# Ordering of the start-up fills and the LSTM bias rows on the vector engine

A Trainium2 kernel in raw Bass, reviewed for correctness before it was run.

## The reference

~~~python
import numpy as np
import jax
import jax.numpy as jnp
def _softmax(x, axis=-1):
    return jax.nn.softmax(x, axis=axis)
def _gelu(x):
    return jax.nn.gelu(x, approximate=True)
def _silu(x):
    return jax.nn.silu(x)
def _sigmoid(x):
    return jax.nn.sigmoid(x)
def _layernorm(x, axis=-1, eps=1e-05):
    m = jnp.mean(x, axis=axis, keepdims=True)
    v = jnp.var(x, axis=axis, keepdims=True)
    return (x - m) / jnp.sqrt(v + eps)
def _scatter_add(tgt, idx, src, axis=0):
    return tgt.at[idx].add(src)
def _segment_sum(src, seg, n):
    return jax.ops.segment_sum(src, seg, n)
kernel_name = 'mk_cond_resid_d2_seqx_r2_fb6e60'
def setup_inputs(seed: int=0):
    np.random.seed(seed)
    _w = jnp.asarray
    def _rec_inputs():
        import jax
        import jax.numpy as jnp
        _rk = jax.random.key(seed)
        x = -0.000125 + 0.9999 * jax.random.normal(jax.random.fold_in(_rk, 1), (8, 512, 512), jnp.float32)
        _lenS = 512 - jax.random.randint(jax.random.fold_in(_rk, 7), (8,), 0, max(1, 512 // 4) + 1, jnp.int32)
        _lenS2 = 512 - jax.random.randint(jax.random.fold_in(_rk, 8), (8,), 0, max(1, 512 // 4) + 1, jnp.int32)
        cond_1024 = -0.00493535 + 1.00056 * jax.random.normal(jax.random.fold_in(_rk, 11), (8, 512), jnp.float32)
        return (x, cond_1024)
    x, cond_1024 = _rec_inputs()
    def _L0_cond_setup():
        import jax, jax.numpy as jnp
        import numpy as np
        N, T, D, H = (64, 256, 512, 512)
        def lstm_scan(x, h0, Wx, Wh, b):
            xW = jnp.einsum('ntd,dg->ntg', x, Wx) + b
            Hdim = h0.shape[1]
            c0 = jnp.zeros_like(h0)
            def step(carry, xw_t):
                prev_h, prev_c = carry
                a = xw_t + prev_h @ Wh
                i = jax.nn.sigmoid(a[:, :Hdim])
                f = jax.nn.sigmoid(a[:, Hdim:2 * Hdim])
                o = jax.nn.sigmoid(a[:, 2 * Hdim:3 * Hdim])
                g = jnp.tanh(a[:, 3 * Hdim:])
                next_c = f * prev_c + i * g
                next_h = o * jnp.tanh(next_c)
                return ((next_h, next_c), next_h)
            _, hs = jax.lax.scan(step, (h0, c0), jnp.swapaxes(xW, 0, 1))
            return jnp.swapaxes(hs, 0, 1)
        key = jax.random.key(seed)
        k1, k2, k3, k4 = jax.random.split(key, 4)
        x = jax.random.normal(k1, (N, T, D), dtype=jnp.float32)
        h0 = jax.random.normal(k2, (N, H), dtype=jnp.float32)
        Wx = jax.random.normal(k3, (D, 4 * H), dtype=jnp.float32) / np.sqrt(D)
        Wh = jax.random.normal(k4, (H, 4 * H), dtype=jnp.float32) / np.sqrt(H)
        b = jnp.zeros((4 * H,), dtype=jnp.float32)
        return {'x': x, 'h0': h0, 'Wx': Wx, 'Wh': Wh, 'b': b}
    _L0_cond_all = _L0_cond_setup()
    _L0_cond_in = {k: v for k, v in _L0_cond_all.items() if k in ('Wx', 'Wh', 'b')}
    del _L0_cond_all
    def _L1_cond_setup():
        import jax, jax.numpy as jnp
        import numpy as np
        key = jax.random.key(seed)
        ks = jax.random.split(key, 8)
        B, L, D, N, K = (4, 2048, 512, 64, 4)
        return {'x': jax.random.normal(ks[0], (B, L, D), dtype=jnp.float32), 'conv_w': jax.random.normal(ks[1], (K, 1, D), dtype=jnp.float32) * 0.1, 'conv_b': jnp.zeros((D,), dtype=jnp.float32), 'Wp': jax.random.normal(ks[2], (D, 2 * N), dtype=jnp.float32) * (1.0 / np.sqrt(D)), 'bp': jnp.zeros((2 * N,), dtype=jnp.float32), 'Ws': jax.random.normal(ks[3], (D, N), dtype=jnp.float32) * (1.0 / np.sqrt(D)), 'bs': jnp.zeros((N,), dtype=jnp.float32), 'A_log': jax.random.normal(ks[4], (N,), dtype=jnp.float32) * 0.02, 'dt_log': jax.random.normal(ks[5], (N,), dtype=jnp.float32) * 0.02, 'Wo': jax.random.normal(ks[6], (N, D), dtype=jnp.float32) * (1.0 / np.sqrt(N)), 'bo': jnp.zeros((D,), dtype=jnp.float32)}
    _L1_cond_all = _L1_cond_setup()
    _L1_cond_in = {k: v for k, v in _L1_cond_all.items() if k in ('conv_b', 'Wp', 'bp', 'Ws', 'bs', 'A_log', 'dt_log', 'Wo', 'bo')}
    del _L1_cond_all
    return {'x': x, 'cond_1024': cond_1024, 'L0_cond_Wx': _L0_cond_in['Wx'], 'L0_cond_Wh': _L0_cond_in['Wh'], 'L0_cond_b': _L0_cond_in['b'], 'L1_cond_conv_b': _L1_cond_in['conv_b'], 'L1_cond_Wp': _L1_cond_in['Wp'], 'L1_cond_bp': _L1_cond_in['bp'], 'L1_cond_Ws': _L1_cond_in['Ws'], 'L1_cond_bs': _L1_cond_in['bs'], 'L1_cond_A_log': _L1_cond_in['A_log'], 'L1_cond_dt_log': _L1_cond_in['dt_log'], 'L1_cond_Wo': _L1_cond_in['Wo'], 'L1_cond_bo': _L1_cond_in['bo']}
def reference(x, cond_1024, L0_cond_Wx, L0_cond_Wh, L0_cond_b, L1_cond_conv_b, L1_cond_Wp, L1_cond_bp, L1_cond_Ws, L1_cond_bs, L1_cond_A_log, L1_cond_dt_log, L1_cond_Wo, L1_cond_bo):
    import jax
    import jax.numpy as jnp
    def _L0_cond_ref(x, h0, Wx, Wh, b):
        import jax, jax.numpy as jnp
        import numpy as np
        N, T, D, H = (64, 256, 512, 512)
        def lstm_scan(x, h0, Wx, Wh, b):
            xW = jnp.einsum('ntd,dg->ntg', x, Wx) + b
            Hdim = h0.shape[1]
            c0 = jnp.zeros_like(h0)
            def step(carry, xw_t):
                prev_h, prev_c = carry
                a = xw_t + prev_h @ Wh
                i = jax.nn.sigmoid(a[:, :Hdim])
                f = jax.nn.sigmoid(a[:, Hdim:2 * Hdim])
                o = jax.nn.sigmoid(a[:, 2 * Hdim:3 * Hdim])
                g = jnp.tanh(a[:, 3 * Hdim:])
                next_c = f * prev_c + i * g
                next_h = o * jnp.tanh(next_c)
                return ((next_h, next_c), next_h)
            _, hs = jax.lax.scan(step, (h0, c0), jnp.swapaxes(xW, 0, 1))
            return jnp.swapaxes(hs, 0, 1)
        return lstm_scan(x, h0, Wx, Wh, b)
    def _L1_cond_ref(x, conv_w, conv_b, Wp, bp, Ws, bs, A_log, dt_log, Wo, bo):
        import jax, jax.numpy as jnp
        import numpy as np
        B, L, D = x.shape
        K = conv_w.shape[0]
        N = Ws.shape[1]
        x_pad = jnp.pad(x, ((0, 0), (K - 1, 0), (0, 0)))
        conv = conv_b + sum((x_pad[:, k:k + L, :] * conv_w[k, 0] for k in range(K)))
        proj = conv @ Wp + bp
        B_t = jax.nn.softplus(proj[..., :N])
        C_t = jnp.tanh(proj[..., N:])
        u = x @ Ws + bs
        A = -jax.nn.softplus(A_log)
        dt = jax.nn.softplus(dt_log)
        decay = 1.0 + dt * A
        def step(state, inputs):
            u_t, b_t, c_t = inputs
            state = decay * state + dt * b_t * u_t
            return (state, c_t * state)
        init = jnp.zeros((B, N), dtype=x.dtype)
        xs = tuple((jnp.swapaxes(a, 0, 1) for a in (u, B_t, C_t)))
        _, ys = jax.lax.scan(step, init, xs, unroll=4)
        y = jnp.swapaxes(ys, 0, 1)
        return y @ Wo + bo
    x = x + _L0_cond_ref(x, cond_1024, L0_cond_Wx, L0_cond_Wh, L0_cond_b)
    x = x + _L1_cond_ref(x, cond_1024[:, None, :], L1_cond_conv_b, L1_cond_Wp, L1_cond_bp, L1_cond_Ws, L1_cond_bs, L1_cond_A_log, L1_cond_dt_log, L1_cond_Wo, L1_cond_bo)
    return x
_drawn_inputs = setup_inputs
def setup_inputs(seed=0):
    import zlib
    import numpy as np
    out = dict(_drawn_inputs(seed))
    spreads = {'L0_cond_b': (0.0, 0.1),
     'L1_cond_conv_b': (0.0, 0.1),
     'L1_cond_bp': (0.0, 0.1),
     'L1_cond_bs': (0.0, 0.1),
     'L1_cond_bo': (0.0, 0.1)}
    factors = {'L1_cond_A_log': 6.591, 'L1_cond_dt_log': 4.592}
    for name, (base, spread) in spreads.items():
        noise = np.random.default_rng([zlib.crc32(name.encode()), seed]).standard_normal(out[name].shape)
        drawn = base * np.exp(spread * noise) if base else spread * noise
        out[name] = jnp.asarray(drawn.astype(out[name].dtype))
    for name, factor in factors.items():
        out[name] = (out[name] * factor).astype(out[name].dtype)
    return out
~~~

## The kernel before

This version failed with a data race:

~~~text
RaceCondition: Single-core race (core 0)
WRITE(bhl) without proper synchronization with prior op WRITE(bhl) which is DVE instruction #9, but this WRITE is only synchronized with DVE instructions through #0.
Prior Instruction I-82922 : DVE Memset out=[dt.float32@bhl_set:[[2048, 33], [1, 2048]]] mode=Const constant=0 
Current Instruction I-82925 : DVE TensorCopy wait:S[s_bias]>=32 out=[dt.float32r@bhl_set:[[2048, 1], [1, 2048]]] in=[dt.float32@xs_set:[[2048, 1], [1, 2048]]]  update:S[s_bl]++1
~~~

Parts that the change does not touch are left out, as marked.

~~~python
import concourse.bass as bass
from concourse import mybir
from contextlib import ExitStack
def lstm_ssm_kernel(nc: bass.Bass, x, cond, Wx, Wh, b, conv_b, Wp, bp, Ws, bs, A_log, dt_log, Wo, bo, out):
    f32 = mybir.dt.float32
    f32r = mybir.dt.float32r
    f16 = mybir.dt.float16
    bf16 = mybir.dt.bfloat16
    i32 = mybir.dt.int32
    ALU = mybir.AluOpType
    ACT = mybir.ActivationFunctionType
    NB, T, D, H, G, N = 8, 512, 512, 512, 4, 64
    KC = D // 128
    TB = 32
    NBLK = T // TB
    COLS = NB * TB
    TAPS = 8
    HALO = (TAPS - 1) * NB
    ROW = HALO + COLS
    TT = TB // 2
    NG = T // TT
    SC = 4096.0
    XR = 4
    HS = 4
    SERIES = 7
    ctx = ExitStack()
    with ctx:
        def sb(name, shape, dt=f32):
            return ctx.enter_context(nc.sbuf_tensor(name, shape, dt))
        def bank(name):
            return ctx.enter_context(nc.psum_tensor(name, [128, 512], f32))
        def sem(name):
            return ctx.enter_context(nc.semaphore(name))
# ... lines 34 to 83 left out
        scratch = nc.dram_tensor("xw_rows", [2, KC, 128, 512], f32, kind="Internal").ap()
# ... lines 85 to 110 left out
        s_h = [sem(f"s_h{q}") for q in range(2)]
        s_max, s_scale, s_wlo, s_first, s_bl, s_hz = (sem(n) for n in ("s_max", "s_scale", "s_wlo", "s_first", "s_bl", "s_hz"))
        s_yadd, s_halo, s_conv = sem("s_yadd"), sem("s_halo"), sem("s_conv")
        s_wxh, s_wxl, s_xlow = sem("s_wxh"), sem("s_wxl"), sem("s_xlow")
# ... lines 115 to 137 left out
        LAST = NBLK - 2
        pieces = [(n, 0, TB) for n in range(NBLK - 1)] + [(NBLK - 1, a, e) for a, e in ((0, 16), (16, 32))]
        NP = len(pieces)
        pieces_of = {n: [i for i, p in enumerate(pieces) if p[0] == n] for n in range(NBLK)}
        MANY = (5, 7, 12)
        EARLY = 8
# ... lines 144 to 170 left out
        PAR = (6, 3)
# ... lines 172 to 209 left out
        END = slot + 1
# ... lines 211 to 323 left out
        def _(pe):
# ... lines 325 to 431 left out
            pe.wait_ge(s_max, KC + 2)
            pe.wait_ge(s_hz, 3)
            pe.matmul(pu[:, 0:128], ones[:, :].bitcast(f32), diag[:, :], start=True, stop=True).then_inc(s_top, 1)
            pe.wait_ge(s_bl, 3)
# ... lines 436 to 565 left out
                act_eng.activation(dst[:, 3, :, :], src[:, 3, :, :], ACT.Copy, scale=top[:, 7:8]).then_inc(s_whi, 1)
            for c in range(KC):
                x_rows(0, c)
            act_eng.wait_ge(s_bits, 1)
            for q in range(2):
                seeds(0, q)
            for t in range(END):
                if t < T:
                    gates(t, 0)
                    if t + 1 < T:
                        seeds(t + 1, 0)
                    gates(t, 1)
                    tanh_c(t, 0)
                    if t + 1 < T:
                        seeds(t + 1, 1)
                    tanh_c(t, 1)
                beside(t)
        @block.vector
        def _(dve):
            def x_low(g, part):
                m, i = g // 2, g % 2
                if part == 0:
                    dve.wait_ge(s_xev, g + 1)
                    if g >= 2:
                        dve.wait_ge(s_xmm, KC * (g - 1))
                ks = slice(2 * part, 2 * part + 2)
                ins = dve.tensor_tensor(xl[:, g % 2, ks, :], yt[:, m % XR, ks, HALO + 128 * i:HALO + 128 * i + 128],
                                        xh[:, g % 2, ks, :].bitcast(f32), ALU.subtract)
                if part:
                    ins.then_inc(s_xlow, 1)
            def w_split(c):
                dve.wait_ge(s_wx[c], 64)
                src = stage(c).rearrange("p k g n -> p (k g) n")
                hi = wxh[:, :, :].rearrange("p k (g c n) -> p (k g) c n", g=G, c=KC)[:, :, c, :]
                lo = wxl[:, :, :].rearrange("p k (g c n) -> p (k g) c n", g=G, c=KC)[:, :, c, :]
                dve.tensor_copy(hi, src).then_inc(s_wxh, 1)
                dve.wait_ge(s_wxh, c + 1)
                dve.tensor_tensor(lo, src, hi.bitcast(f32), ALU.subtract).then_inc(s_wxl, 1)
            def w_low(k):
                dve.wait_ge(s_whi, k + 1)
                for g in range(G):
                    ins = dve.scalar_tensor_tensor(
                        wlo[:, k, :, :].rearrange("p c (g u) -> p g c u", g=G)[:, g, :, :],
                        wst[:, k, :].rearrange("p (g c u) -> p g c u", g=G, u=32)[:, g, :, :],
                        top[:, 7:8] if g == 3 else scale[:, 0:1],
                        whi[:, k, :, :].rearrange("p c (g u) -> p g c u", g=G)[:, g, :, :], ALU.mult, ALU.subtract)
                ins.then_inc(s_wlo, 1)
            def open_(t, q):
                dve.wait_ge(s_rec[q], t + 1)
                dve.transpose(tr[q][:, :, :, :].rearrange("p g z b -> p (g z b)"),
                              rec[q][:, 128 * (t % 2):128 * (t % 2) + 128]).then_inc(s_tr[q], 1)
            def add(t, q):
                dve.wait_ge(s_tr[q], t + 1)
                dve.tensor_tensor(pre[q][:, :, :], tr[q][:, :, 0, :], tr[q][:, :, 1, :], ALU.add).then_inc(s_add[q], 1)
            def product(t, q):
                dve.wait_ge(s_tg[q], t + 1)
                dve.scalar_tensor_tensor(prod[q][:, :, :], act[q][:, 0:2, :], 1.0, act[q][:, 3:5, :],
                                         ALU.add, ALU.mult).then_inc(s_prod[q], 1)
            def cell(t, q):
                dve.wait_ge(s_prod[q], t + 1)
                dve.scalar_tensor_tensor(act[q][:, 4, :], prod[q][:, 1, :], 0.5, prod[q][:, 0, :],
                                         ALU.mult, ALU.add).then_inc(s_c[q], 1)
            def high(t, q):
                dve.wait_ge(s_tc[q], t + 1)
                dve.wait_ge(s_os[q], t + 1)
                dve.tensor_tensor(hb[t % 2][:, 2 * q:2 * q + 2, 16:24], osc[q][:, :].rearrange("p (c b) -> p c b", c=2),
                                  tc[q][:, :].rearrange("p (c b) -> p c b", c=2), ALU.mult).then_inc(s_hh[q], 1)
            def low(t, q):
                dve.wait_ge(s_hh[q], t + 1)
                dve.wait_ge(s_h32[q], t + 1)
                dve.tensor_tensor(hb[t % 2][:, 2 * q:2 * q + 2, 24:32], h32[:, 2 * q:2 * q + 2, t % HS, :],
                                  hb[t % 2][:, 2 * q:2 * q + 2, 16:24], ALU.subtract).then_inc(s_h[q], 1)
            def output(t):
                n = t // TB
                if t % TB == HS - 1:
                    dve.wait_ge(s_xlow, 2 * n + 2)
                at = HALO + NB * (t % TB - HS + 1)
                y = yt[:, n % XR, :, at:at + HS * NB]
                dve.scalar_tensor_tensor(y, h32[:, :, :, :].rearrange("p k s b -> p k (s b)"), 0.5 / SC, y,
                                         ALU.mult, ALU.add).then_inc(s_yadd, 1)
            def y_halo(n):
                if n == 0:
                    dve.memset(yt[:, 0, :, 0:HALO], 0.0).then_inc(s_halo, 1)
                    return
                dve.wait_ge(s_yadd, TB * n // HS)
                dve.tensor_copy(yt[:, n % XR, :, 0:HALO], yt[:, (n - 1) % XR, :, COLS:ROW]).then_inc(s_halo, 1)
            def conv(i, part, c, z):
                n, a, e, cols = span(i)
                lo, hi, taps = parts_of(i)[part]
                k = taps[z]
                cvv = cv[:, c, NB * (lo - a):NB * (hi - a)]
                src = yt[:, n % XR, c, NB * (lo + k):NB * (hi + k)]
                last = hi - 1 + k - (TAPS - 1)
                if last >= 0 and (z == 0 or part):
                    dve.wait_ge(s_yadd, (TB * n + last) // HS + 1)
                if z == 0:
                    dve.wait_ge(s_halo, n + 1)
                    if i:
                        dve.wait_ge(s_bcmm, i)
                    dve.tensor_scalar(cvv, src, cond_col(k, c), convb_col(c), ALU.mult, ALU.add).then_inc(s_conv, 1)
                else:
                    dve.wait_ge(s_conv, conv_count[i, c, part, z - 1])
                    dve.scalar_tensor_tensor(cvv, src, cond_col(k, c), cvv, ALU.mult, ALU.add).then_inc(s_conv, 1)
            def soft(key, name, z, cols):
                S = lambda a: a[:, 0:cols]
                if name == "den":
                    dve.wait_ge(s_ssig, key + 1)
                    dve.tensor_scalar(S(av), S(sg), -1.0, 2.0, ALU.mult, ALU.add).then_inc(s_den, 1)
                elif name == "rcp":
                    some = slice(z * cols // rcp_parts(key), (z + 1) * cols // rcp_parts(key))
                    dve.wait_ge(s_den, key + 1)
                    dve.reciprocal(acc[:, some], av[:, some]).then_inc(s_rcp, 1)
                elif name == "w":
                    dve.wait_ge(s_rcp, rcp_count[key])
                    dve.tensor_tensor(S(sg), S(sg), S(acc), ALU.mult).then_inc(s_w, 1)
                elif name == "w2":
                    dve.wait_ge(s_w, key + 1)
                    dve.tensor_tensor(S(w2), S(sg), S(sg), ALU.mult).then_inc(s_w2, 1)
                elif name == "top":
                    dve.wait_ge(s_w2, key + 1)
                    dve.tensor_scalar(S(acc), S(w2), 1.0 / (2 * SERIES + 1), None, ALU.mult).then_inc(s_ser, 1)
                elif name == "term":
                    i = SERIES - 1 - z
                    dve.wait_ge(s_ser, (SERIES + 1) * key + 1 + z)
                    dve.scalar_tensor_tensor(S(acc), S(acc), 1.0 / (2 * i + 1), S(w2) if i else S(sg),
                                             ALU.add, ALU.mult).then_inc(s_ser, 1)
                elif name == "sum":
                    dve.wait_ge(s_ser, (SERIES + 1) * (key + 1))
                    dve.wait_ge(s_pos, key + 1)
                    dve.scalar_tensor_tensor(S(sp), S(acc), 2.0, S(sp), ALU.mult, ALU.add).then_inc(s_sp, 1)
            def post(i, name, z):
                n, a, e, cols = span(i)
                if name == "drive":
                    dve.wait_ge(s_sp, i + 3)
                    dve.wait_ge(s_usb, i + 1)
                    dve.scalar_tensor_tensor(sp[:, 0:cols], sp[:, 0:cols], dtv[:, 0:1], us[:, 0:cols],
                                             ALU.mult, ALU.mult).then_inc(s_drive, 1)
                elif name == "scan":
                    if z == 0:
                        dve.wait_ge(s_drive, i + 1)
                    init = 0.0
                    if i:
                        before = pieces[i - 1][2] - pieces[i - 1][1]
                        init = st[:, (i - 1) % 2, before - 1, z:z + 1]
                    ins = dve.tensor_tensor_scan(st[:, i % 2, 0:e - a, z], dec[:, 0:e - a], sp[:, z:cols:NB], init,
                                                 ALU.mult, ALU.add)
                    if z == NB - 1:
                        ins.then_inc(s_scan, 1)
                elif name == "ys":
                    dve.wait_ge(s_scan, i + 1)
                    dve.wait_ge(s_ct, i + 1)
                    if n >= 2:
                        dve.wait_ge(s_omm, 2 * (n - 2) + 2)
                    dve.tensor_tensor(ys[0:N, n % 2, NB * a:NB * e], ct[:, 0:cols],
                                      st[:, i % 2, 0:e - a, :].rearrange("p t b -> p (t b)"),
                                      ALU.mult).then_inc(s_ys, 1)
                else:
                    soft(i + 2, name, z, cols)
            def param(j):
                key = 0 if j <= par_order.index("dtv") else 1
                name = par_order[j]
                if name == "dtv":
                    dve.wait_ge(s_sp, key + 1)
                    dve.tensor_copy(dtv[:, key:key + 1], sp[:, 0:1]).then_inc(s_dtv, 1)
                elif name == "decay":
                    dve.wait_ge(s_dtv, 2)
                    dve.tensor_tensor(decay[:, :], dtv[:, 0:1], dtv[:, 1:2], ALU.mult).then_inc(s_dec, 1)
                    dve.wait_ge(s_dec, 2)
                    dve.tensor_scalar(decay[:, :], decay[:, :], -1.0, 1.0, ALU.mult, ALU.add).then_inc(s_dec, 1)
                    dve.wait_ge(s_dec, 3)
                    dve.tensor_scalar(dec[:, :], dec[:, :], decay[:, 0:1], None, ALU.mult).then_inc(s_dec, 1)
                else:
                    z = par_order[:j].count(name) - key * (SERIES if name == "term" else 1)
                    soft(key, name, z, 1)
            def beside(t):
                if (t + 1) % TB == 0 and t + 1 < T:
                    y_halo((t + 1) // TB)
                for i in range(NP):
                    order = conv_order(i)
                    for lo, hi, first, rate in conv_when[i]:
                        for j in due(t, first, rate, hi - lo):
                            conv(i, *order[lo + j])
                    order = post_order(i)
                    for j in due(t, *post_when[i], len(order)):
                        post(i, order[j], order[:j].count(order[j]))
                for g in range(2, NG):
                    for part in range(2):
                        if ev_when(g) + 2 + part == t:
                            x_low(g, part)
                for j in due(t, *PAR, len(par_order)):
                    param(j)
            dve.memset(ys[N:N + 1, :, :], 1.0).then_inc(s_ones, 1)
            dve.memset(dec[:, :], 1.0).then_inc(s_dec, 1)
            for q in range(2):
                dve.memset(act[q][:, 4, :], 0.0).then_inc(s_c[q], 1)
                dve.memset(hb[q][:, :, :], 0.0)
                dve.memset(h0b[q][:, :, :], 0.0).then_inc(s_hz, 1)
            dve.memset(bhl[:, :].bitcast(f32), 0.0)
            dve.memset(ones[:, :].bitcast(f32), 1.0).then_inc(s_hz, 1)
            dve.wait_ge(s_bias, 32)
            brow = [xs[z:z + 1, :, :].rearrange("p c n -> p (c n)") for z in (0, 32)]
            for z in range(2):
                dve.tensor_copy(bhl[32 * z:32 * z + 1, :], brow[z]).then_inc(s_bl, 1)
            dve.wait_ge(s_bl, 2)
            dve.tensor_tensor(bhl[32:33, :], brow[1], bhl[32:33, :].bitcast(f32), ALU.subtract).then_inc(s_bl, 1)
            for g in range(2):
                for part in range(2):
                    x_low(g, part)
            dve.wait_ge(s_vt, 1)
            dve.tensor_copy(vecT[:, :], pbc[:, 0:52]).then_inc(s_vecT, 1)
            dve.wait_ge(s_st, 1)
            dve.tensor_copy(smT[:, :], po[0:N, 0:5]).then_inc(s_smT, 1)
            dve.wait_ge(s_vecT, 1)
            dve.tensor_scalar(h0f[:, 0, :, :], vecT[:, 20:52].rearrange("p (b c) -> p c b", c=KC), 2.0 * SC, None,
                              ALU.mult).then_inc(s_first, 1)
            dve.wait_ge(s_first, 1)
            dve.tensor_copy(h0b[0][:, :, 16:24], h0f[:, 0, :, :]).then_inc(s_first, 1)
            dve.wait_ge(s_first, 2)
            dve.tensor_tensor(h0f[:, 1, :, :], h0f[:, 0, :, :], h0b[0][:, :, 16:24], ALU.subtract).then_inc(s_first, 1)
            dve.wait_ge(s_first, 3)
            dve.tensor_copy(h0b[0][:, :, 24:32], h0f[:, 1, :, :]).then_inc(s_first, 1)
            dve.wait_ge(s_first, 4)
            dve.tensor_tensor(h0b[1][:, :, 16:24], h0f[:, 1, :, :], h0b[0][:, :, 24:32], ALU.subtract).then_inc(s_first, 1)
            dve.wait_ge(s_first, 5)
            for q in range(2):
                dve.sem_inc(s_h[q], 1)
            for k in range(KC):
                dve.wait_ge(s_wh[k], 16)
                dve.tensor_reduce(top[:, k:k + 1], wst[:, k, :], mybir.AxisListType.X, ALU.max,
                                  apply_absolute_value=True).then_inc(s_max, 1)
            dve.wait_ge(s_max, KC)
            dve.tensor_reduce(top[:, 4:5], top[:, 0:KC], mybir.AxisListType.X, ALU.max).then_inc(s_max, 1)
            dve.wait_ge(s_ident, 1)
            dve.wait_ge(s_max, KC + 1)
            dve.tensor_scalar(diag[:, :], ident[:, :], top[:, 4:5], None, ALU.mult).then_inc(s_max, 1)
            dve.wait_ge(s_top, 1)
            dve.tensor_reduce(top[:, 5:6], pu[:, 0:128], mybir.AxisListType.X, ALU.max).then_inc(s_max, 1)
            dve.wait_ge(s_max, KC + 3)
            dve.tensor_scalar(top[:, 6:7], top[:, 5:6], 2.0 ** -40, None, ALU.max).then_inc(s_max, 1)
            dve.wait_ge(s_max, KC + 4)
            dve.tensor_scalar(topi[:, 0:1], top[:, 6:7].bitcast(i32), 0x7F800000, None, ALU.bitwise_and).then_inc(s_max, 1)
            dve.wait_ge(s_max, KC + 5)
            dve.tensor_scalar(topi[:, 1:2], topi[:, 0:1], float(127 << 23), -1.0, ALU.subtract, ALU.mult).then_inc(s_max, 1)
            dve.wait_ge(s_max, KC + 6)
            dve.tensor_scalar(scale[:, 0:1].bitcast(i32), topi[:, 1:2], float(140 << 23), None, ALU.add).then_inc(s_max, 1)
            dve.wait_ge(s_max, KC + 7)
            dve.tensor_scalar(top[:, 7:8], scale[:, 0:1], 2.0, None, ALU.mult)
            dve.tensor_scalar(scale[:, 2:3], scale[:, 0:1], 2.0 * SC, None, ALU.mult)
            dve.tensor_scalar(scale[:, 3:4], scale[:, 0:1], 4.0 * SC, None, ALU.mult)
            dve.tensor_scalar(scale[:, 1:2], topi[:, 0:1].bitcast(f32), 2.0 ** -15 / SC, None, ALU.mult).then_inc(s_scale, 1)
            dve.wait_ge(s_scale, 1)
            for k in range(KC):
                w_split(k)
                w_low(k)
            y_halo(0)
            for t in range(END):
                if t < T:
                    open_(t, 0)
                    add(t, 0)
                    open_(t, 1)
                    product(t, 0)
                    add(t, 1)
                    cell(t, 0)
                    product(t, 1)
                    high(t, 0)
                    cell(t, 1)
                    low(t, 0)
                    high(t, 1)
                    low(t, 1)
                    if (t + 1) % HS == 0:
                        output(t)
                beside(t)
_INS = ['x', 'cond_1024', 'L0_cond_Wx', 'L0_cond_Wh', 'L0_cond_b', 'L1_cond_conv_b', 'L1_cond_Wp', 'L1_cond_bp',
        'L1_cond_Ws', 'L1_cond_bs', 'L1_cond_A_log', 'L1_cond_dt_log', 'L1_cond_Wo', 'L1_cond_bo']
_OUTS = [((8, 512, 512), 'float32')]
def kernel(**inputs):
    import numpy as _np
    import concourse.bacc as _bacc
    from concourse import mybir as _mybir
    from concourse.bass_utils import run_bass_kernel_spmd as _run
    nc = _bacc.Bacc("TRN2", target_bir_lowering=False, num_devices=1)
    arrays, args = {}, []
    for name in _INS:
        a = _np.ascontiguousarray(inputs[name])
        arrays[f"in_{name}_dram"] = a
        args.append(nc.dram_tensor(f"in_{name}_dram", a.shape, _mybir.dt.from_np(a.dtype), kind="ExternalInput").ap())
    for i, (shape, dtype) in enumerate(_OUTS):
        dt = _mybir.dt.from_np(_np.dtype(dtype))
        args.append(nc.dram_tensor(f"out_{i}_dram", shape, dt, kind="ExternalOutput").ap())
    lstm_ssm_kernel(nc, *args)
    r = _run(nc, [arrays], core_ids=[0])
    got = tuple(r.results[0][f"out_{i}_dram"] for i in range(len(_OUTS)))
    return got[0]
~~~

## The change

The input bias is split into a rounded float32r row and a remainder row. These sit on partitions 0 and 32 of `bhl`, with zeros between them, so that a ones matmul can add the bias at nearly full float32 accuracy. The vector engine zeroes `bhl`, copies both staged bias rows into it, then subtracts to leave the remainder on row 32. The change makes the vector engine wait on the semaphore raised by its own last start-up fill before it overwrites the zeroed rows.

~~~diff
--- before.py
+++ after.py
@@ -762,8 +762,9 @@
                 dve.memset(h0b[q][:, :, :], 0.0).then_inc(s_hz, 1)
             dve.memset(bhl[:, :].bitcast(f32), 0.0)
             dve.memset(ones[:, :].bitcast(f32), 1.0).then_inc(s_hz, 1)
             dve.wait_ge(s_bias, 32)
+            dve.wait_ge(s_hz, 3)
             brow = [xs[z:z + 1, :, :].rearrange("p c n -> p (c n)") for z in (0, 32)]
             for z in range(2):
                 dve.tensor_copy(bhl[32 * z:32 * z + 1, :], brow[z]).then_inc(s_bl, 1)
             dve.wait_ge(s_bl, 2)
~~~

## The check

The check is the build for the chip, then a run in the instruction-level simulator with its race detector on. The run must end, and the outputs must be finite and agree with the reference within bounds. The ways it can end:

A. it passes
B. a data race: two accesses to the same memory (SBUF, PSUM or DRAM) that nothing orders, a PSUM bank conflict among them
C. a semaphore race: a wait that different increments can meet, or an increment or clear that is not ordered with a wait and can change what the wait sees
D. deadlock or hang: instructions wait on each other for ever, whether the build finds the cycle, the simulator stops, or the run times out
E. NaN or inf turns up in an output or on the way
F. wrong values: finite, but they differ from the reference by more than the check allows
G. a read of memory that was never written or still holds another tile's data, or an access out of bounds
H. the build refuses the kernel: no space, an operand or instruction that the hardware rules do not allow, or a check of the builder such as low-precision accumulation
I. the chip stops the program with an error

## The review, before the run

**The reported race.** The `bhl` memset carries no increment, and the copies waited only for `s_bias`, which vouches for no vector instruction. The Trainium skill's "VectorE: DVE Perf Modes" says that the drain between two vector ops is no data fence, so a semaphore is needed.

The new line is `dve.wait_ge(s_hz, 3)`. Before it, the vector engine issues these instructions:
- #1 is the `ys` fill and #2 the `dec` fill.
- #3 to #5 are `act`, `hb` and `h0b` for q=0, with `s_hz` = 1 after #5.
- #6 to #8 are the same for q=1, with `s_hz` = 2 after #8.
- #9 is the `bhl` memset.
- #10 is `ones`, with `s_hz` = 3.

The value 3 can only come from #10. The old report counts order as "through #n", so waiting on #10 covers #9. Both copies are then ordered after the zero fill.

**Deadlock.** All three increments precede the wait in the same queue, and none depends on anything later. The wait always ends.

**Semaphore use.** The visible increments of `s_hz` are these three. PE waits for the same final value in `pe.wait_ge(s_hz, 3)`. No second producer or clear appears in the code shown.

**Rest of the bias path.**
- The two copies raise `s_bl` to 2, and `dve.wait_ge(s_bl, 2)` orders the in-place subtraction after both.
- The subtraction raises `s_bl` to 3, and PE waits for 3.
- Its two SBUF inputs, `brow[1]` and `bhl[32:33]`, both start at partition 32, so they share a quadrant.
- The memset covers 33 partitions, so rows 1 to 31 are zero if the matmul reads across them.
- Row 0 holds the rounded bias and row 32 the remainder, so the numerics are right.

**Other fills without an increment.**
- `hb[q]` has none, but the same wait now covers it.
- `h0b` is rewritten only after waits that come later still.
- The `ys` fill is on row N while results go to rows 0 to N-1, which are disjoint.
- The `dec` counts are 1 (fill), 2 (product), 3 (one minus) and 4 (scaled), with waits 2 and 3 between them.

**Start-up chains.**
- `s_first` goes 1 to 5, each step waited for before its result is read.
- `s_max` is KC after the reductions and reaches KC+7 at the scale write, with waits at each step.
- The four writes after KC+7 touch separate columns, and the last raises `s_scale`.
- The scales agree: 2·SC in the seeds against `2.0 ** -15 / SC` on the way out, with the cell state held as 2c.

**Step loop.**
- `tr` to `pre`, `prod` to the cell slot, and `hb` high to low are each waited for by count t+1.
- Overwrites one step later are ordered by the recurrence itself, through `s_rec`, `s_tg` and `s_tc`.
- `output` runs after `low(t, 1)`, which has waited for `s_h32[1]`. For q=0, `low(t, 0)` waited earlier.
- The series waits use `(SERIES + 1) * key`, which matches one "top" plus seven "term" increments.
- The reciprocal writes `acc` only after waiting for a `den` that is later than the previous key's `sum`, provided the windows of consecutive pieces do not overlap.

**Build rules.** The earlier version built and reached simulation. One wait adds no operand.

**Least trusted.** The reuse of `xs` deserves the least trust. `brow` reads `xs` on the vector engine, and a tensor of this shape could be used again as a staging buffer. A later DMA into it must be ordered after the subtraction that takes `s_bl` to 3, and those lines are not shown. Next come the hidden schedules (`post_when`, `conv_when`) and the hidden evacuations into `yt`. The earlier run stopped near the start, so it says little about races later on. The regularity of the visible waits argues that the missing one was an isolated omission.

Chances: A 64%, B 17%, C 4%, D 3%, E 1%, F 5%, G 3%, H 2%, I 1%.

Forecast: A.

## The result

The version passed the check.

## Why

The changed place is the start-up fill of `bhl` and the two copies over it. The report on the version before names the memset as "DVE instruction #9" and says that the copy was "only synchronized with DVE instructions through #0".

Counting from the first fill in the vector block gives the same number:
- `ys` is 1 and `dec` is 2.
- `act`, `hb` and `h0b` are 3 to 5 for q=0 and 6 to 8 for q=1.
- `bhl` is 9 and `ones` is 10.

The `bhl` memset raises nothing. The copy waited only for `s_bias`, and the report shows that this put no vector fill in order before it.

The visible code raises `s_hz` three times: after instruction 5, after instruction 8 and after instruction 10. So `dve.wait_ge(s_hz, 3)` is met only when `ones` has finished. The detector tracks the engine as "through" a number, so order through 10 takes in 9. That reading was an inference before the run. The pass bears it out, because `bhl` still has no increment of its own and this wait is the only change.

Small slips would have undone it (not run):
- A wait for 2 is met by instruction 8, one short of the memset, and leaves the same race.
- Swapping the two memsets while the increment stays on `ones` would let count 3 arrive with the `bhl` fill still unordered.
- A wait for 4 has no fourth increment in the visible code, and the vector queue would stop there.
- A wait placed after the two copies would come too late.

The other links of the bias path:
- The copies take `s_bl` to 2, and `dve.wait_ge(s_bl, 2)` stands before the subtraction, which reads and rewrites row 32.
- The subtraction takes `s_bl` to 3, and `pe.wait_ge(s_bl, 3)` holds PE until the remainder row is final.
- PE also waits for `s_hz` at 3 before it reads `ones`, as it did before.

The same idiom appears elsewhere: an instruction without an increment, then a counted one on the same engine. The write of `top[:, 7:8]` after `s_max` reaches KC + 7 is uncounted. The last of the four writes there raises `s_scale`, and `dve.wait_ge(s_scale, 1)` precedes the readers in `w_low`. In `x_low` only part 1 raises `s_xlow`. The scans raise `s_scan` only at `z == NB - 1`. The pass covers these too.

The version before is the only other run shown, and its report says nothing of anything after that copy. Order in the step loop, any reuse of `xs` and the hidden schedules are therefore vouched for only by this pass. It shows that they hold as scheduled here. It does not show which hidden line orders each one, nor how near the numbers come to the bounds.

## On a chip

The Trainium skill's "VectorE: DVE Perf Modes" warns of a trn2 fault in which semaphore increments raised at a high rate by one engine can deadlock another, and this kernel's vector engine raises one on nearly every step instruction; no chip run is shown, so that stays open. The new wait itself rests on an increment attached to a vector instruction, the kind that the skill's PSUM page says fires on completion. That is the completion of `ones`; that the `bhl` fill has finished by then rests on the vector queue being a strict FIFO, as the same page says, and no chip run here tests it.

## The review in hindsight

The forecast was right. The deciding step was the numbered list of fills, with `bhl` at #9 and `ones` at #10, joined to the report's "through" wording: "so waiting on #10 covers #9". The list reproduces the report's own number for the memset, which ties the count to the tool and not only to a reading of the code.

The review also checked that the value 3 has a single last producer in the same queue, which closes both the short-count and the deadlock suspicions as far as the code shown goes.

It placed its doubt in a possible later reuse of `xs`, behind lines that are left out, and the pass shows no fault there. No real flaw stands out. The claim that `acc` is safe was rightly given a condition, that the windows of consecutive pieces do not overlap.

## What to carry to other kernels

Program order on the vector engine does not count as order between a write and a later instruction of that engine that touches the same bytes; give the later one a wait on a semaphore. Here the increment sits on a later vector instruction, `ones`, and not on the `bhl` fill itself. Where that is done, check that the later instruction is one the engine's datapath executes, or an explicit drain, since an increment on a nop or a bare semaphore instruction does not show that earlier work is complete unless the engine has waited for that work or drained before it, and that the awaited value cannot be reached before that instruction finishes. When such a wait is added, number the instructions in issue order, list every increment of the semaphore with its running count, and check that the awaited count lands at or after the write being protected.
